# A change to a kernel

A Trainium2 kernel in raw Bass. Each change is traced through the code before it is run; then its result is given, and at the end why.

## The inputs

From the reference program:

~~~python
kernel_name = 'mk_early_fusion_d2_tok_img4096_r4_d87b9f'
~~~

The reference program's inputs, by name, type and shape:

~~~text
x: float32 [16, 128, 64, 2]
txt: float32 [16, 77, 1024]
L0_tok_log_dt: float32 [128, 2]
L0_tok_Lambda: float32 [64, 2]
L0_attn_weight: float32 [1024, 1024]
L0_attn_mask: int32 [1024, 1024]
L0_ffn_w_gate: float32 [512, 1024]
L0_ffn_s_wgate: float32 [512]
L0_ffn_w_up: float32 [512, 1024]
L0_ffn_s_wup: float32 [512]
L0_ffn_w_down: float32 [1024, 512]
L0_ffn_s_wdown: float32 [1024]
L0_ffn_inv_gate: float32 [1024]
L0_ffn_inv_up: float32 [1024]
L0_ffn_inv_inter: float32 [512]
L1_attn_mask: int32 [1024, 1024]
L1_attn_weight: float32 [1024, 1024]
L1_attn_bias: float32 [1024]
L1_ffn_w_up_codes: int32 [2818048]
L1_ffn_w_up_absmax: float32 [44032]
L1_ffn_b_up: float32 [2752]
L1_ffn_w_up_lora_a: float32 [1024, 16]
L1_ffn_w_up_lora_b: float32 [16, 2752]
L1_ffn_w_down_codes: int32 [2818048]
L1_ffn_w_down_absmax: float32 [44032]
L1_ffn_b_down: float32 [1024]
L1_ffn_w_down_lora_a: float32 [2752, 16]
L1_ffn_w_down_lora_b: float32 [16, 1024]
~~~

## The kernel

This version passes the check below. Parts that the changes do not touch are left out, as marked.

~~~python
import math
from contextlib import ExitStack
import numpy as np
import concourse.bass as bass
import concourse.mybir as mybir
F32 = mybir.dt.float32
F16 = mybir.dt.float16
BF16 = mybir.dt.bfloat16
I32 = mybir.dt.int32
ALU = mybir.AluOpType
ACT = mybir.ActivationFunctionType
AX = mybir.AxisListType
P = 128
B, HCH, NST, TXT, D = 16, 128, 64, 77, 1024
TOK_TILES = B * HCH // P
TXT_ROWS = B * TXT
TXT_TILES = -(-TXT_ROWS // P)
TILES = TOK_TILES + TXT_TILES
ROWS = TILES * P
KC = D // P
HALF = 512
# ... lines 22 to 24 left out
HJ = -(-HID // P)
RANK = 16
NFB = 64
TB = 256
BLOCKS = ROWS // TB
XS = 64.0
WS = 1024.0
# ... lines 32 to 47 left out
def semaphores(nc, ctx, prefix):
# ... lines 49 to 57 left out
def mixer(nc, io, h0, keep):
    NA, NB = D // P, P
    G = 16
# ... lines 61 to 63 left out
    with ExitStack() as ctx:
        sb = lambda n, s, d=F32: ctx.enter_context(nc.sbuf_tensor("mix_" + n, s, d))
        sem = semaphores(nc, ctx, "mix_")
# ... lines 67 to 108 left out
        ps = ctx.enter_context(nc.psum_tensor("mix_ps", [P, G, NB], F32))
        loaded, chain, act_done = sem("loaded"), sem("chain"), sem("act_done")
        angle1, angle2, mag2, e2_mag = sem("angle1"), sem("angle2"), sem("mag2"), sem("e2_mag")
        e2_sin, e2_ready, m1_ready, m1u = sem("e2_sin"), sem("e2_ready"), sem("m1_ready"), sem("m1u")
        k_done, k_taken, k_stored, txt_copied = sem("k_done"), sem("k_taken"), sem("k_stored"), sem("txt_copied")
        uv_ready, gchain = sem("uv_ready"), sem("gchain")
        e2_made = sem("e2_made")
# ... lines 116 to 118 left out
        def _(sp):
# ... lines 120 to 123 left out
            nc.sync.dma_start(ldt[:], io["ldt"].unsqueeze(0).to_broadcast([P, 2, HCH])).then_inc(loaded, 16)
            nc.sync.dma_start(cst[:], io["mixc"][:]).then_inc(loaded, 16)
            nc.sync.dma_start(h0[B * HCH:ROWS, :], io["txt"][:]).then_inc(txt_copied, 16)
            with sp.Fori(0, STEPS) as g:
                sp.wait_ge(k_taken, g + 2)
                for a in range(NA):
                    nc.sync.dma_start(h0v[:, bass.ds(g * G, G), a, :], ev[a * B:(a + 1) * B]).then_inc(k_stored, 16)
# ... lines 131 to 133 left out
        def _(dve):
# ... lines 135 to 178 left out
            for i, dst in enumerate((X, Y)):
                yv, kv = U[:, 0:HCH // 2].rearrange("p h c -> p (h c)"), V[:, 0:HCH // 2].rearrange("p h c -> p (h c)")
                d2 = dst.rearrange("p h a -> p (h a)")
                link(v.tensor_tensor(yv.rearrange("p (h a) -> p h a", a=NA), dtn[:].unsqueeze(2).to_broadcast([P, HCH, NA]),
                                     pa[:].unsqueeze(1).to_broadcast([P, HCH, NA]), ALU.mult))
                link(v.tensor_scalar(kv, yv, cst[:, i:i + 1], MAGIC, ALU.add, ALU.add))
                link(v.tensor_scalar(kv, kv, MAGIC, None, ALU.subtract))
                link(v.scalar_tensor_tensor(out=d2, in0=yv, scalar=cst[:, i:i + 1], in1=kv, op0=ALU.add, op1=ALU.subtract))
            v.tensor_tensor(er[:], dre[:].unsqueeze(2).to_broadcast([P, HCH, NA]),
                            pa[:].unsqueeze(1).to_broadcast([P, HCH, NA]), ALU.mult).then_inc(angle1, 1)
# ... lines 189 to 192 left out
            link(v.scalar_tensor_tensor(out=fl(cr[:]), in0=fl(cr[:]), scalar=-2.0, in1=fl(em[:]), op0=ALU.mult, op1=ALU.add))
            link(v.tensor_tensor(ci[:], ex[:], sn[:, 0:2], ALU.mult))
            link(v.tensor_scalar(tmp[:], ci[:, 1], lam[:, 1:2], None, ALU.mult))
            link(v.scalar_tensor_tensor(out=xr[:], in0=cr[:, 1], scalar=lam[:, 0:1], in1=tmp[:], op0=ALU.mult, op1=ALU.subtract))
            link(v.tensor_scalar(tmp[:], ci[:, 1], lam[:, 0:1], None, ALU.mult))
            link(v.scalar_tensor_tensor(out=xi[:], in0=cr[:, 1], scalar=lam[:, 1:2], in1=tmp[:], op0=ALU.mult, op1=ALU.add))
            link(v.tensor_tensor(tmp[:], xr[:], xr[:], ALU.mult))
            link(v.tensor_tensor(mg[:], xi[:], xi[:], ALU.mult))
            link(v.scalar_tensor_tensor(out=mg[:], in0=mg[:], scalar=1e-7, in1=tmp[:], op0=ALU.add, op1=ALU.add))
# ... lines 202 to 204 left out
            link(v.tensor_tensor(fr[:], fr[:], tmp[:], ALU.add))
# ... lines 206 to 208 left out
            link(v.tensor_tensor(fi[:], fi[:], tmp[:], ALU.subtract))
            link(v.tensor_tensor(fi[:], fi[:], mg[:], ALU.mult))
            bc = lambda t: t[:].unsqueeze(2).to_broadcast([P, HCH, B])
            link(v.tensor_tensor(U[:], w[:, 0], bc(fr), ALU.mult))
            link(v.tensor_tensor(tw[:], w[:, 1], bc(fi), ALU.mult))
            link(v.tensor_tensor(U[:], U[:], tw[:], ALU.subtract))
            link(v.tensor_tensor(V[:], w[:, 0], bc(fi), ALU.mult))
            link(v.tensor_tensor(tw[:], w[:, 1], bc(fr), ALU.mult))
            link(v.tensor_tensor(V[:], V[:], tw[:], ALU.add))
# ... lines 218 to 222 left out
            with dve.Fori(0, STEPS) as g:
                hs = bass.ds(g * G, G)
# ... lines 225 to 230 left out
                step(v.tensor_tensor(y2[:], dtn[:, hs].unsqueeze(2).to_broadcast([P, G, NB]),
                                     pb[:].unsqueeze(1).to_broadcast([P, G, NB]), ALU.mult))
                step(v.tensor_scalar(f2(k2), f2(y2), cst[:, 2:3], MAGIC, ALU.add, ALU.add))
                step(v.tensor_scalar(f2(k2), f2(k2), MAGIC, None, ALU.subtract))
                v.scalar_tensor_tensor(out=f2(y2), in0=f2(y2), scalar=cst[:, 2:3], in1=f2(k2),
                                       op0=ALU.add, op1=ALU.subtract).then_inc(angle2, 1)
                dve.wait_ge(k_done, g + 1)
                step(v.tensor_tensor(m2[:], V[:, hs].unsqueeze(2).to_broadcast([P, G, NA, B]),
                                     Y[:, hs].unsqueeze(3).to_broadcast([P, G, NA, B]), ALU.mult))
                dve.wait_ge(m1u, g + 1)
                v.tensor_tensor(m1[:], m1[:], m2[:], ALU.add).then_inc(m1_ready, 1)
                assert c[0] == K
        @blk.scalar
        def _(act):
            act.wait_ge(angle1, 1)
            nc.scalar.activation(sn[:], nt[:], ACT.Sin, scale=TWO_PI)
            nc.scalar.activation(X[:], X[:], ACT.Sin, scale=TWO_PI)
            nc.scalar.activation(Y[:], Y[:], ACT.Sin, scale=TWO_PI)
# ... lines 249 to 251 left out
            with act.Fori(0, STEPS) as g:
# ... lines 253 to 255 left out
                nc.scalar.activation(y2[:], y2[:], ACT.Sin, scale=TWO_PI).then_inc(e2_sin, 1)
                act.wait_ge(k_done, g + 2)
                act.wait_ge(k_stored, g * (NA * 16) + NA * 16)
                nc.scalar.activation(ev[:], ps[:], ACT.Copy).then_inc(k_taken, 1)
        @blk.gpsimd
        def _(pool):
            pool.wait_ge(uv_ready, 1)
            pool.sem_inc(e2_made, 1)
            with pool.Fori(0, STEPS) as g:
                hs = bass.ds(g * G, G)
                pool.wait_ge(e2_made, g + 1)
                nc.gpsimd.tensor_tensor(e2[:], dre[:, hs].unsqueeze(2).to_broadcast([P, G, NB]),
                                        pb[:].unsqueeze(1).to_broadcast([P, G, NB]), ALU.mult).then_inc(mag2, 1)
                pool.wait_ge(k_done, g + 1)
                nc.gpsimd.tensor_tensor(m1[:], U[:, hs].unsqueeze(2).to_broadcast([P, G, NA, B]),
                                        X[:, hs].unsqueeze(3).to_broadcast([P, G, NA, B]), ALU.mult).then_inc(m1u, 1)
# ... lines 272 to 275 left out
        def _(pe):
            pe.sem_inc(k_done, 1)
            with pe.Fori(0, STEPS) as g:
# ... lines 279 to 281 left out
                for h in range(G):
                    last = nc.tensor.matmul(ps[:, h], m1[:, h].rearrange("p a c -> p (a c)"), s2[:, h],
                                            start=True, stop=True)
                last.then_inc(k_done, 1)
def run_steps(eng, tasks):
    lo = min(-off for off, n, _ in tasks)
    hi = max(n - off for off, n, _ in tasks)
    cuts = sorted({c for off, n, _ in tasks for c in (-off, n - off)} | {lo, hi})
    def step(s, active):
        for off, _, do in active:
            do(s + off, (s + off) % 2, (s + off) // 2)
    for a, b in zip(cuts, cuts[1:]):
        active = [x for x in tasks if -x[0] <= a and b <= x[1] - x[0]]
        if a % 2 and a < b:
            step(a, active)
            a += 1
        if (b - a) // 2 >= 2 and a >= 0:
            with eng.Fori(a // 2, b // 2) as i:
                for c in range(2):
                    for off, _, do in active:
                        k, q = divmod(c + off, 2)
                        do(2 * i + (2 * k + q), q, i + k)
            a = b // 2 * 2
        for s in range(a, b):
            step(s, active)
def masked_weights(nc, ctx, name, w_hi, w_lo, w_in, mask_in, ones_blocks, psum, mask, w, phase_sem):
    BW = 32
    NG = D // BW
    part = ctx.enter_context(nc.sbuf_tensor(f"{name}_part", [P, NG], F32))
    on = ctx.enter_context(nc.sbuf_tensor(f"{name}_on", [P, NG], F32))
    sem = lambda n: phase_sem(f"m_{n}")
    loaded, summed, blocks, on_ready, masked, hi_done, lo_done = (
        sem(n) for n in ("w_loaded", "mask_summed", "block_sums", "on_ready", "w_masked", "w_hi_done", "w_lo_done"))
    chunk = lambda t, k: t[:, bass.ds(k, 1), :].rearrange("p o n -> p (o n)")
    def sp_steps(sp):
        sp.sem_inc(lo_done, 1)
        with sp.Fori(0, KC) as k:
            sp.wait_ge(lo_done, k + 1)
            nc.sync.dma_start(mask[:], mask_in[bass.ds(k, 1)].rearrange("o p n -> (o p) n")).then_inc(loaded, 16)
            nc.sync.dma_start(w[:], w_in[bass.ds(k, 1)].rearrange("o p n -> (o p) n")).then_inc(loaded, 16)
    def dve_steps(dve):
        with dve.Fori(0, KC) as k:
            dve.wait_ge(loaded, 32 * k + 32)
            nc.vector.tensor_reduce(part[:], mask[:].rearrange("p (g i) -> p g i", i=BW), AX.X, ALU.add).then_inc(summed, 1)
            dve.wait_ge(blocks, k + 1)
            nc.vector.tensor_scalar(on[:], psum[:, 0:NG], 0.0, WS, ALU.is_gt, ALU.mult).then_inc(on_ready, 1)
            dve.wait_ge(on_ready, k + 1)
            wv = w[:].rearrange("p (g i) -> p g i", i=BW)
            nc.vector.tensor_tensor(wv, wv, on[:].unsqueeze(2).to_broadcast([P, NG, BW]), ALU.mult).then_inc(masked, 1)
            dve.wait_ge(hi_done, k + 1)
            nc.vector.tensor_tensor(chunk(w_lo, k), w[:], chunk(w_hi, k), ALU.subtract).then_inc(lo_done, 1)
    def act_steps(act):
        with act.Fori(0, KC) as k:
            act.wait_ge(masked, k + 1)
            nc.scalar.activation(chunk(w_hi, k), w[:], ACT.Copy).then_inc(hi_done, 1)
    def pe_steps(pe):
        with pe.Fori(0, KC) as k:
            pe.wait_ge(summed, k + 1)
            nc.tensor.matmul(psum[:, 0:NG], ones_blocks[:], part[:], start=True, stop=True).then_inc(blocks, 1)
    return sp_steps, dve_steps, act_steps, pe_steps, lo_done
def projection(nc, io, keep, layer, h_in, h_out, w_in, mask_in, bias_in, codes_in, absmax_in, la_in, lb_in,
               wq_out, is_up, xt_out):
    ident, ones_blocks = keep
    NU, NR = HJ, 6 if xt_out is not None else 4
    with ExitStack() as ctx:
        nm = f"pj{layer}_"
        sb = lambda n, s, d=F32: ctx.enter_context(nc.sbuf_tensor(nm + n, s, d))
        pb = lambda n, s, d=F32: ctx.enter_context(nc.psum_tensor(nm + n, s, d))
        sem = semaphores(nc, ctx, nm)
        two = lambda n, s, d=F32: [sb(f"{n}{i}", s, d) for i in range(2)]
        w_hi, w_lo = sb("w_hi", [P, KC, D], F16), sb("w_lo", [P, KC, D], F16)
        hring = sb("hring", [P, NR, D])
        xn = sb("xn", [P, D])
        xh, xl = two("xh", [P, D], F16), two("xl", [P, D], F16)
        xth, xtl = two("xth", [P, KC, P], F16), two("xtl", [P, KC, P], F16)
        st, mv = two("st", [P, 12]), two("mv", [P, 5])
        mhalf = sb("mhalf", [P, 1])
        bias = sb("bias", [P, D])
# ... lines 360 to 381 stand in the diff
        (lora_zero, lora_hi, lora_parts, pow_const, stats, aggr, var_ready, rstd_ready, xn_ready, hi_ready, lo_ready,
         transposed, xt_ready, mm_done, out_ready, biased, u_ready, rise_lines, fall_lines, rise_part, rise_ready,
         fall_part, fall_ready, shape_ready, scaled, lora_done, wfull, w_hi_ready, w_lo_ready) = (sem(n) for n in (
# ... lines 385 to 393 stand in the diff
        h = lambda i, q: hring[:, bass.ds((i % (NR // 2)) * 2 + q, 1), :].rearrange("p o d -> p (o d)")
        DESCALE = 1.0 / (XS * WS)
        SL = math.sqrt(WS)
        @blk.sync
        def _(sp):
            nc.sync.dma_start(offs[:], io["nf4_offs"][:]).then_inc(consts, 16)
            sp.wait_ge(lora_zero, 1)
            for g in range(3):
                nc.sync.dma_start(la[32 * g:32 * g + RANK], la_in[:]).then_inc(consts, 16)
                nc.sync.dma_start(lb[32 * g:32 * g + RANK], lb_in[:]).then_inc(consts, 16)
            if bias_in is not None:
                nc.sync.dma_start(bias[:], bias_in.unsqueeze(0).to_broadcast([P, D])).then_inc(consts, 16)
            mw[0](sp)
            sp.wait_ge(mw[4], KC + 1)
            for q in range(2):
                sp.sem_inc(h_stored[q], 16 * (NR // 2))
                sp.sem_inc(h_loaded[q], 16)
            def load_rows(t, q, i):
                sp.wait_ge(h_stored[q], 16 * i + 16)
# ... lines 413 to 424 stand in the diff
                else:
                    sp.wait_ge(xn4_ready, t + 1)
                sp.wait_ge(h_stored[q], 16 * i + 16 * (NR // 2))
                nc.sync.dma_start(h_out[bass.ds(t * P, P), :], h(i, q)).then_inc(h_stored[q], 16)
            def store_weights(t, q, i):
                sp.wait_ge(w_lo_ready, t + 2)
# ... lines 431 to 438 stand in the diff
                sp.wait_ge(w_stored[q], 16 * (1 + NU // 2))
                if xt_out is not None:
                    sp.wait_ge(x_stored[q], 16 * (1 + TILES // 2))
# ... lines 442 to 449 stand in the diff
            dve.wait_ge(lora_parts, 1)
            v.tensor_tensor(lah[32:48], la[32:48], lah[32:48], ALU.subtract)
            v.tensor_tensor(lbh[64:80], lb[64:80], lbh[64:80], ALU.subtract).then_inc(lora_parts, 1)
            mw[1](dve)
# ... lines 454 to 460 stand in the diff
            if xt_out is not None:
                dve.sem_inc(lo4_ready, 1)
            def moments(t, q, src, st, mv, s_stats, s_aggr, s_var):
                v.memset(mv[q][:, 4:5], 0.0)
                for half in range(2):
                    last = v.bn_stats(st[q][:, 6 * half:6 * half + 6], src[:, HALF * half:HALF * (half + 1)])
                last.then_inc(s_stats, 1)
                dve.wait_ge(s_stats, t + 1)
                v.memset(mv[q][:, 4:5], 0.0)
                v.bn_aggr(mv[q][:, 0:2], st[q][:]).then_inc(s_aggr, 1)
                dve.wait_ge(s_aggr, t + 1)
                v.tensor_scalar(mv[q][:, 2:3], mv[q][:, 1:2], EPS, XS ** -2, ALU.add, ALU.mult).then_inc(s_var, 1)
            def row_moments(t, q, i):
                dve.wait_ge(h_loaded[q], 16 * i + 32)
                moments(t, q, h(i, q), st, mv, stats, aggr, var_ready)
            def normalise(t, q, i):
                dve.wait_ge(rstd_ready, t + 1)
                dve.wait_ge(lo_ready, t + 1)
                v.tensor_scalar(xn[:], h(i, q), mv[q][:, 0:1], mv[q][:, 3:4], ALU.subtract, ALU.mult).then_inc(xn_ready, 1)
            def low_part(t, q, i):
                dve.wait_ge(hi_ready, t + 1)
# ... lines 482 to 511 stand in the diff
                for half in range(2):
                    cols = h(i, q)[:, HALF * half:HALF * (half + 1)]
                    last = v.scalar_tensor_tensor(out=cols, in0=pO[q][:, half], scalar=DESCALE, in1=cols,
                                                  op0=ALU.mult, op1=ALU.add)
                last.then_inc(out_ready, 1)
            def moments4(t, q, i):
                dve.wait_ge(out_ready, t + 3)
                moments(t, q, h(i, q), st4, mv4, stats4, aggr4, var4)
            def normalise4(t, q, i):
                dve.wait_ge(rstd4, t + 1)
                dve.wait_ge(lo4_ready, t + 1)
                v.tensor_scalar(xn4[:], h(i, q), mv4[q][:, 0:1], mv4[q][:, 3:4], ALU.subtract, ALU.mult).then_inc(xn4_ready, 1)
            def low_part4(t, q, i):
# ... lines 525 to 547 stand in the diff
                act.sem_inc(w_stored[q], 16)
            def copy_transposed(t, q, i):
                act.wait_ge(transposed, t + 3)
                act.wait_ge(mm_done, t + 1)
                A(xth[q][:], pT[0][:], ACT.Copy)
                A(xtl[q][:], pT[1][:], ACT.Copy).then_inc(xt_ready, 1)
            def high_part(t, q, i):
# ... lines 555 to 572 stand in the diff
                A(wq[q][:, 0], wf[:], ACT.Copy).then_inc(w_hi_ready, 1)
            def high_part4(t, q, i):
                act.wait_ge(xn4_ready, t + 1)
                act.wait_ge(transposed4, t + 1)
                A(xh4[:], xn4[:], ACT.Copy).then_inc(hi4_ready, 1)
# ... lines 578 to 589 stand in the diff
            G.memset(mhalf[:], -0.5).then_inc(pow_const, 1)
            pool.wait_ge(pow_const, 1)
            pool.wait_ge(mw[4], KC + 1)
            def inverse_root(t, q, i):
                pool.wait_ge(var_ready, t + 1)
                G.tensor_tensor(mv[q][:, 3:4], mv[q][:, 2:3], mhalf[:], ALU.pow).then_inc(rstd_ready, 1)
            def inverse_root4(t, q, i):
# ... lines 597 to 615 stand in the diff
            mw[3](pe)
            pe.wait_ge(mw[4], KC + 1)
            pe.wait_ge(lora_parts, 2)
            pe.sem_inc(transposed, 2)
            pe.sem_inc(mm_done, 2)
            if xt_out is not None:
                pe.sem_inc(transposed4, 1)
            def turn(src_hi, src_lo):
                for k in range(KC):
                    nc.tensor.transpose(pT[0][:, k], src_hi[:, k * P:(k + 1) * P], ident[:])
                for k in range(KC):
                    last = nc.tensor.transpose(pT[1][:, k], src_lo[:, k * P:(k + 1) * P], ident[:])
                return last
            def transpose_rows(t, q, i):
                pe.wait_ge(lo_ready, t + 2)
# ... lines 631 to 640 stand in the diff
                for k in range(KC):
                    for n, (a, b) in enumerate(((xth, w_hi), (xth, w_lo), (xtl, w_hi))):
                        last = mm(pO[q][:, half], a[q][:, k], b[:, k, cols],
                                  start=(k == 0 and n == 0), stop=(k == KC - 1 and n == 2))
                return last
            def first_half(t, q, i):
                pe.wait_ge(xt_ready, t + 2)
                pe.wait_ge(out_ready, t + 1)
                product(q, 0)
            def lora(t, q, i):
                pe.wait_ge(wfull, t + 1)
                if is_up:
                    for k in range(KC):
                        last = mm(pL[:, k // 4, (k % 4) * P:(k % 4 + 1) * P], lah[:, k * P:(k + 1) * P],
                                  lbh[:, bass.ds(t * P, P)], start=True, stop=True)
                else:
                    for half in range(2):
                        last = mm(pL[:, half], lah[:, bass.ds(t * P, P)], lbh[:, HALF * half:HALF * (half + 1)],
                                  start=True, stop=True)
                last.then_inc(lora_done, 1)
            def second_half(t, q, i):
                product(q, 1).then_inc(mm_done, 1)
            run_steps(pe, [(1, TILES, transpose_rows)] + [(-3, TILES, transpose_rows4)] * (xt_out is not None)
                      + [(0, TILES, first_half), (0, NU, lora), (0, TILES, second_half)])
def swiglu(nc, io, ident, h_in, h_out):
    NR = 8
    with ExitStack() as ctx:
        nm = "ff_"
        sb = lambda n, s, d=F32: ctx.enter_context(nc.sbuf_tensor(nm + n, s, d))
        pb = lambda n, s, d=F32: ctx.enter_context(nc.psum_tensor(nm + n, s, d))
        sem = semaphores(nc, ctx, nm)
        two = lambda n, s, d=F32: [sb(f"{n}{i}", s, d) for i in range(2)]
        hring = sb("hring", [P, NR, D])
        stage = [sb(f"stage{i}", [P, 8 * FI]) for i in range(3)]
        wg, wu, wd = sb("wg", [P, KC, FI], F16), sb("wu", [P, KC, FI], F16), sb("wd", [P, FC, D], F16)
        sg, su, sd = sb("sg", [P, FI]), sb("su", [P, FI]), sb("sd", [P, D])
        ig, iu, ii = sb("ig", [P, D]), sb("iu", [P, D]), sb("ii", [P, FI])
        mhalf = sb("mhalf", [P, 1])
        st, mv = two("st", [P, 12]), two("mv", [P, 5])
        xb = two("xb", [P, D], BF16)
        xsg, xsu = two("xsg", [P, D]), two("xsu", [P, D])
        am = two("am", [P, 2])
        scring = sb("scring", [P, 4, 2])
        sc, iv = two("sc", [P, 2]), two("iv", [P, 2])
        tg, tu = sb("tg", [P, D]), sb("tu", [P, D])
        qg, qu = two("qg", [P, D], F16), two("qu", [P, D], F16)
        qgT, quT = two("qgT", [P, KC, P], F16), two("quT", [P, KC, P], F16)
        gs, us, sl = sb("gs", [P, FI]), sb("us", [P, FI]), sb("sl", [P, FI])
        inter, ib, xi, ti = sb("inter", [P, FI]), sb("ib", [P, FI], BF16), sb("xi", [P, FI]), sb("ti", [P, FI])
        qi, qiT = sb("qi", [P, FI], F16), sb("qiT", [P, FC, P], F16)
        ami, sci, ivi = two("ami", [P, 1]), two("sci", [P, 1]), two("ivi", [P, 1])
        y = sb("y", [P, D])
        pTg, pTu, pTi = pb("pTg", [P, KC, P], F16), pb("pTu", [P, KC, P], F16), pb("pTi", [P, FC, P], F16)
        pG, pU, pD = pb("pG", [P, HALF]), pb("pU", [P, HALF]), pb("pD", [P, 2, HALF])
        h_loaded = [sem(f"h_loaded{i}") for i in range(2)]
        h_stored = [sem(f"h_stored{i}") for i in range(2)]
        w_loaded = [sem(f"w_loaded{i}") for i in range(3)]
        names = ("consts w_ready pow_const stats aggr var_ready rstd_ready xb_ready xsg_ready xsu_ready amax_u amax_g scale "
                 "scale_inv tg_ready tu_ready q_ready turned qT_ready gate_up gate_s up_s silu_ready inter_ready clipped "
                 "xi_ready amax_i scale_i scale_i_inv ti_ready qi_ready turned_i qiT_ready down y_ready out_ready"
                 ).split()
        S = dict(zip(names, (sem(n) for n in names)))
        h = lambda i, q: hring[:, bass.ds((i % (NR // 2)) * 2 + q, 1), :].rearrange("p o d -> p (o d)")
        def scale_of(i, q):
            return scring[:, bass.ds((i % 2) * 2 + q, 1), :].rearrange("p o n -> p (o n)")
        blk = ctx.enter_context(nc.Block())
        N_CONST = 6
        @blk.sync
        def _(sp):
# ... lines 710 to 712 left out
            for dst, src in ((sg, "sg"), (su, "su"), (sd, "sd"), (ig, "ig"), (iu, "iu"), (ii, "ii")):
                nc.sync.dma_start(dst[:], io[src].unsqueeze(0).to_broadcast([P, dst.shape[1]])).then_inc(S["consts"], 16)
# ... lines 715 to 717 left out
            def load_rows(t, q, i):
                sp.wait_ge(h_stored[q], 16 * i + 16)
                sp.wait_ge(h_loaded[q], 16 * i + 16)
                nc.sync.dma_start(h(i, q), h_in[bass.ds(t * P, P), :]).then_inc(h_loaded[q], 16)
            def store_rows(t, q, i):
                sp.wait_ge(S["out_ready"], t + 2)
                sp.wait_ge(h_stored[q], 16 * i + 16 * (NR // 2))
                nc.sync.dma_start(h_out[bass.ds(t * P, P), :], h(i, q)).then_inc(h_stored[q], 16)
            run_steps(sp, [(4, TILES, load_rows), (-3, TILES, store_rows)])
            for q in range(2):
                sp.wait_ge(h_stored[q], 16 * (NR // 2 + TILES // 2))
        @blk.vector
        def _(dve):
# ... lines 731 to 744 left out
            def moments(t, q, i):
                dve.wait_ge(h_loaded[q], 16 * i + 32)
                for half in range(2):
                    last = v.bn_stats(st[q][:, 6 * half:6 * half + 6], h(i, q)[:, HALF * half:HALF * (half + 1)])
                last.then_inc(S["stats"], 1)
# ... lines 750 to 753 left out
                v.tensor_scalar(mv[q][:, 2:3], mv[q][:, 1:2], EPS, None, ALU.add).then_inc(S["var_ready"], 1)
            def normalise(t, q, i):
                dve.wait_ge(S["rstd_ready"], t + 1)
                dve.wait_ge(S["xsu_ready"], t + 1)
                v.tensor_scalar(xb[q][:], h(i, q), mv[q][:, 0:1], mv[q][:, 3:4], ALU.subtract, ALU.mult).then_inc(S["xb_ready"], 1)
# ... lines 759 to 768 left out
            def scales(t, q, i):
# ... lines 770 to 772 left out
                v.tensor_scalar(sc[q][:], am[q][:], 1.0 / QMAX, 1e-8, ALU.mult, ALU.max).then_inc(S["scale"], 1)
                dve.wait_ge(S["scale"], t + 1)
                v.reciprocal(iv[q][:], sc[q][:]).then_inc(S["scale_inv"], 1)
            def quantise(t, q, i):
                dve.wait_ge(S["tg_ready"], t + 3)
                dve.wait_ge(S["turned"], t + 1)
                v.tensor_scalar(qg[q][:], tg[:], MAGIC, QMAX, ALU.subtract, ALU.min)
                dve.wait_ge(S["tu_ready"], t + 3)
                v.tensor_scalar(qu[q][:], tu[:], MAGIC, QMAX, ALU.subtract, ALU.min).then_inc(S["q_ready"], 1)
# ... lines 782 to 805 left out
            def quantise_inter(t, q, i):
                dve.wait_ge(S["ti_ready"], t + 2)
                dve.wait_ge(S["turned_i"], t + 1)
                v.tensor_scalar(qi[:], ti[:], MAGIC, QMAX, ALU.subtract, ALU.min).then_inc(S["qi_ready"], 1)
# ... lines 810 to 823 left out
        def _(act):
            A = nc.scalar.activation
            for n, dst in enumerate((wg, wu, wd)):
                act.wait_ge(w_loaded[n], 16)
                last = A(dst.rearrange("p k n -> p (k n)"), stage[n][:], ACT.Copy)
            last.then_inc(S["w_ready"], 1)
# ... lines 830 to 833 left out
            def to_integers(t, q, i):
                act.wait_ge(S["scale_inv"], t + 1)
                act.wait_ge(S["q_ready"], t + 1)
                A(tg[:], xsg[q][:], ACT.Copy, scale=iv[q][:, 0:1], bias=MAGIC).then_inc(S["tg_ready"], 1)
                A(tu[:], xsu[q][:], ACT.Copy, scale=iv[q][:, 1:2], bias=MAGIC).then_inc(S["tu_ready"], 1)
            def silu(t, q, i):
                act.wait_ge(S["gate_s"], t + 2)
                act.wait_ge(S["inter_ready"], t + 1)
                A(sl[:], gs[:], ACT.Silu).then_inc(S["silu_ready"], 1)
            def to_integers_inter(t, q, i):
                act.wait_ge(S["scale_i_inv"], t + 1)
                act.wait_ge(S["qi_ready"], t + 1)
                A(ti[:], xi[:], ACT.Copy, scale=ivi[q][:], bias=MAGIC).then_inc(S["ti_ready"], 1)
            run_steps(act, [(-2, TILES, to_integers_inter), (2, TILES, to_integers), (-1, TILES, silu)])
        @blk.gpsimd
        def _(pool):
            G = nc.gpsimd
            G.memset(mhalf[:], -0.5).then_inc(S["pow_const"], 1)
# ... lines 852 to 857 left out
            def inverse_root(t, q, i):
                pool.wait_ge(S["var_ready"], t + 1)
                G.tensor_tensor(mv[q][:, 3:4], mv[q][:, 2:3], mhalf[:], ALU.pow).then_inc(S["rstd_ready"], 1)
            def smooth_up(t, q, i):
# ... lines 862 to 864 left out
                G.tensor_tensor(xsu[q][:], xb[q][:], iu[:], ALU.mult).then_inc(S["xsu_ready"], 1)
            def gate_times_up(t, q, i):
# ... lines 867 to 869 left out
                G.tensor_tensor(inter[:], sl[:], us[:], ALU.mult).then_inc(S["inter_ready"], 1)
            def smooth_inter(t, q, i):
                pool.wait_ge(S["clipped"], t + 2)
                pool.wait_ge(S["ti_ready"], t + 1)
                G.tensor_tensor(xi[:], ib[:], ii[:], ALU.mult).then_inc(S["xi_ready"], 1)
            def add_rows(t, q, i):
                pool.wait_ge(S["y_ready"], t + 2)
                G.tensor_tensor(h(i, q), h(i, q), y[:], ALU.add).then_inc(S["out_ready"], 1)
# ... lines 878 to 880 left out
        def _(pe):
# ... lines 882 to 887 left out
            def turn(t, q, i):
                pe.wait_ge(S["q_ready"], t + 2)
                pe.wait_ge(S["qT_ready"], t + 1)
                for src, dst in ((qg, pTg), (qu, pTu)):
                    for k in range(KC):
                        last = nc.tensor.transpose(dst[:, k], src[q][:, k * P:(k + 1) * P], ident[:])
                last.then_inc(S["turned"], 1)
            def turn_inter(t, q, i):
                pe.wait_ge(S["qi_ready"], t + 2)
                pe.wait_ge(S["qiT_ready"], t + 1)
                for k in range(FC):
                    last = nc.tensor.transpose(pTi[:, k], qi[:, k * P:(k + 1) * P], ident[:])
                last.then_inc(S["turned_i"], 1)
            def gate_and_up(t, q, i):
# ... lines 902 to 906 left out
                for k in range(KC):
                    last = mm(pU[:], quT[q][:, k], wu[:, k], start=(k == 0), stop=(k == KC - 1))
                last.then_inc(S["gate_up"], 1)
            def down_product(t, q, i):
                pe.wait_ge(S["qiT_ready"], t + 2)
                pe.wait_ge(S["y_ready"], t + 1)
                for half in range(2):
                    for k in range(FC):
                        last = mm(pD[:, half], qiT[:, k], wd[:, k, HALF * half:HALF * (half + 1)],
                                  start=(k == 0), stop=(k == FC - 1))
                last.then_inc(S["down"], 1)
            run_steps(pe, [(1, TILES, turn), (-2, TILES, turn_inter), (0, TILES, gate_and_up), (-2, TILES, down_product)])
def nf4_forward(nc, io, h_in, out, xt_in, wup_in, wdn_in):
    TT = TB // P
    with ExitStack() as ctx:
        nm = "nf_"
        sb = lambda n, s, d=F32: ctx.enter_context(nc.sbuf_tensor(nm + n, s, d))
        pb = lambda n, s, d=F32: ctx.enter_context(nc.psum_tensor(nm + n, s, d))
        sem = semaphores(nc, ctx, nm)
# ... lines 926 to 935 left out
        consts = sem("consts_loaded")
        up_loaded, dn_loaded = ([sem(f"{n}_loaded{i}") for i in range(2)] for n in ("up", "dn"))
        xt_loaded = [sem(f"xt_loaded{i}") for i in range(2)]
        hr_loaded = [sem(f"hr_loaded{i}") for i in range(2 * TT)]
        hr_stored = [sem(f"hr_stored{i}") for i in range(2 * TT)]
        up_done, relu_ready, hi_ready, lo_ready, down_done, y_done, biased, y_out, bias_ready = (sem(n) for n in (
# ... lines 942 to 945 left out
        def _(sp):
            nc.sync.dma_start(bu[:], io["bu"][:]).then_inc(consts, 16)
            nc.sync.dma_start(bd[:], io["bd"].unsqueeze(0).to_broadcast([P, D])).then_inc(consts, 16)
# ... lines 949 to 955 left out
            def load_rows(first, u):
                nc.sync.dma_start(hr[:, u], rows(h_in, first, u)).then_inc(hr_loaded[u], 16)
            load_x(0, 0)
            for j in range(HJ):
                for dst, src, done in ((wup, wup_in, up_loaded[j % 2]), (wdn, wdn_in, dn_loaded[j % 2])):
                    if j >= 2:
                        sp.wait_ge(done, 16 * (j // 2))
                    flat = "p s k n -> p (s k n)" if dst is wup else "p s n -> p (s n)"
                    nc.sync.dma_start(dst[:, j].rearrange(flat), src[j * P:(j + 1) * P, :]).then_inc(done, 16)
# ... lines 965 to 967 left out
            def next_x(b, q, i):
                first, = first_rows(b + 2, 1)
# ... lines 970 to 985 left out
        def _(act):
            act.sem_inc(relu_ready, 2)
            act.sem_inc(hi_ready, 1)
            with act.Fori(0, BLOCKS * HJ // 2) as n:
                for q in range(2):
# ... lines 991 to 998 left out
                    nc.scalar.activation(x2h[q][:], r[:], ACT.Copy).then_inc(hi_ready, 1)
        @blk.vector
        def _(dve):
# ... lines 1002 to 1005 left out
            def bias_column(j, q):
                v.tensor_scalar(bj[q][:], bu[:, bass.ds(j, 1)], HS, None, ALU.mult).then_inc(bias_ready, 1)
            def low_part(c, q, next_j):
                dve.wait_ge(hi_ready, c + 2)
                v.tensor_tensor(x2l[q][:], r[:], x2h[q][:], ALU.subtract).then_inc(lo_ready, 1)
                bias_column(next_j, q)
            def take_output(b):
                dve.wait_ge(y_done, b + 1)
                for u in range(2 * TT):
                    dve.wait_ge(biased, 2 * TT * b + u + 1)
                    v.scalar_tensor_tensor(out=hr[:, u], in0=pY[u // 2][u % 2][:], scalar=1.0 / (HS * WS),
                                           in1=hr[:, u], op0=ALU.mult, op1=ALU.add).then_inc(y_out, 1)
# ... lines 1018 to 1035 left out
        def _(pool):
            pool.wait_ge(consts, 32)
            with pool.Fori(0, BLOCKS) as b:
                for u in range(2 * TT):
                    pool.wait_ge(hr_loaded[u], 16 * b + 16)
                    nc.gpsimd.tensor_tensor(hr[:, u], hr[:, u], bd[:, HALF * (u % 2):HALF * (u % 2 + 1)],
                                            ALU.add).then_inc(biased, 1)
        @blk.tensor
        def _(pe):
            mm = nc.tensor.matmul
            pe.sem_inc(down_done, 2)
            def up(b, j, i, q, par):
                pe.wait_ge(relu_ready, HJ * b + j + 1)
                pe.wait_ge(up_loaded[q], 16 * i + 16)
                for k in range(KC):
                    for n, (w, x) in enumerate(((0, 0), (1, 0), (0, 1))):
                        last = mm(pU[q][:, 0:TB].rearrange("p (s n) -> p s n", n=P),
                                  wup[:, bass.ds(j, 1), w, k].rearrange("p o n -> p (o n)"), xt[:, par, :, x, k],
                                  start=(k == 0 and n == 0), stop=(k == KC - 1 and n == 2))
                last.then_inc(up_done, 1)
            def down(b, j, i, q, first=False, final=False):
# ... lines 1057 to 1060 left out
                for s in range(TT):
                    for n, (x, w) in enumerate(((x2h, 0), (x2h, 1), (x2l, 0))):
                        for half in range(2):
                            last = mm(pY[s][half][:], x[q][:, s * P:(s + 1) * P],
                                      wdn[:, bass.ds(j, 1), w, HALF * half:HALF * (half + 1)].rearrange("p o n -> p (o n)"),
                                      start=(first and n == 0), stop=(final and n == 2))
                last.then_inc(down_done, 1)
# ... lines 1068 to 1089 left out
def constants(nc, io, ident, ones_blocks, ident32):
    with ExitStack() as ctx:
        loaded = semaphores(nc, ctx, "const_")("loaded")
        blk = ctx.enter_context(nc.Block())
        @blk.sync
        def _(sp):
            nc.sync.dma_start(ident32[:], io["ident"][:]).then_inc(loaded, 16)
            nc.sync.dma_start(ones_blocks[:], io["ones_blocks"][:]).then_inc(loaded, 16)
# ... lines 1098 to 1102 left out
def build(nc, io, out):
# ... lines 1104 to 1107 left out
    with ExitStack() as ctx:
        ident = ctx.enter_context(nc.sbuf_tensor("ident", [P, P], F16))
        ones_blocks = ctx.enter_context(nc.sbuf_tensor("ones_blocks", [P, P], F32))
        with nc.sbuf_tensor("ident32", [P, P], F32) as ident32:
# ... lines 1112 to 1119 left out
def kernel(**a):
# ... lines 1121 to 1123 left out
    A = {k: np.asarray(v) for k, v in a.items()}
# ... lines 1125 to 1171 left out
~~~

## The check

Each version is built for the chip and then run in the instruction-level simulator with its race detector on. The run must end, and the outputs must be finite and agree with the reference within bounds. A version can fail by a data race, a semaphore race, a deadlock, NaN or inf, wrong values, a read of memory that it has not written, or a refusal by the build. The simulator fills memory that was never written with NaN and refuses most reads of bytes that still belong to an earlier tile.

## Change 1, to the kernel above

~~~diff
--- before.py
+++ after.py
@@ -360,22 +360,24 @@
         pT = [pb(f"pT{i}", [P, KC, P], F16) for i in range(2)]
         pO = [pb(f"pO{i}", [P, 2, HALF]) for i in range(2)]
         pL = pb("pL", [P, 2, HALF])
-        codes, amax, u = two("codes", [P, D], I32), two("amax", [P, D]), two("u", [P, D])
-        ln = [sb(f"ln{i}", [P, D]) for i in range(8)]
+        codes, amax, u = sb("codes", [P, D], I32), two("amax", [P, D]), two("u", [P, D], F16)
+        lines_buf = sb("lines", [P, 2, 8, D])
+        ln = [[lines_buf[:, q, k] for k in range(8)] for q in range(2)]
         offs = sb("offs", [P, 8])
         wf = sb("wf", [P, D])
         wq = two("wq", [P, 2, D], F16)
         lw, rw = (D, HJ * P) if is_up else (HJ * P, D)
         LK = 64 + RANK
-        la, lah = sb("la", [LK, lw]), sb("lah", [LK, lw], F16)
-        lb, lbh = sb("lb", [LK, rw]), sb("lbh", [LK, rw], F16)
+        lah, lbh = sb("lah", [LK, lw], F16), sb("lbh", [LK, rw], F16)
+        la, lb = (lines_buf[0:LK, q].rearrange("p k n -> p (k n)")[:, 0:n] for q, n in ((0, lw), (1, rw)))
         if xt_out is not None:
             xn4, xh4, xl4 = sb("xn4", [P, D]), sb("xh4", [P, D], F16), sb("xl4", [P, D], F16)
             xt4 = two("xt4", [P, 2, KC, P], F16)
             st4, mv4 = two("st4", [P, 12]), two("mv4", [P, 5])
         h_loaded = [sem(f"h_loaded{i}") for i in range(2)]
         h_stored = [sem(f"h_stored{i}") for i in range(2)]
-        c_loaded = [sem(f"codes_loaded{i}") for i in range(2)]
+        c_loaded = sem("codes_loaded")
+        a_loaded = [sem(f"absmax_loaded{i}") for i in range(2)]
         w_stored = [sem(f"nf4_stored{i}") for i in range(2)]
         x_stored = [sem(f"x4_stored{i}") for i in range(2)]
         consts = sem("consts_loaded")
@@ -385,9 +387,9 @@
             "lora_zero lora_hi lora_parts pow_const stats aggr var_ready rstd_ready xn_ready hi_ready lo_ready "
             "transposed xt_ready mm_done out_ready biased u_ready rise_lines fall_lines rise_part rise_ready "
             "fall_part fall_ready shape_ready scaled lora_done wfull w_hi_ready w_lo_ready").split())
-        (stats4, aggr4, var4, rstd4, xn4_ready, hi4_ready, lo4_ready, transposed4, xt4_ready) = (sem(n) for n in (
-            "stats4 aggr4 var4 rstd4 xn4_ready hi4_ready lo4_ready transposed4 xt4_ready").split())
-        mw = masked_weights(nc, ctx, nm + "m", w_hi, w_lo, w_in, mask_in, ones_blocks, pL[:, 0], codes[0], amax[0], sem)
+        (stats4, aggr4, var4, rstd4, xn4_ready, hi4_ready, lo4_ready, transposed4, xt4_ready, xt4_low_ready) = (sem(n) for n in (
+            "stats4 aggr4 var4 rstd4 xn4_ready hi4_ready lo4_ready transposed4 xt4_ready xt4_low_ready").split())
+        mw = masked_weights(nc, ctx, nm + "m", w_hi, w_lo, w_in, mask_in, ones_blocks, pL[:, 0], codes, amax[0], sem)
         blk = ctx.enter_context(nc.Block())
         rise, fall = nf4_lines()
         n_const = 1 + 6 + (bias_in is not None)
@@ -413,12 +415,13 @@
                 sp.wait_ge(h_loaded[q], 16 * i + 16)
                 nc.sync.dma_start(h(i, q), h_in[bass.ds(t * P, P), :]).then_inc(h_loaded[q], 16)
             def load_codes(t, q, i):
-                sp.wait_ge(u_ready, t + 1)
+                sp.wait_ge(u_ready, t + 2)
+                nc.sync.dma_start(codes[:], codes_in[bass.ds(t * P, P), :]).then_inc(c_loaded, 16)
+            def load_absmax(t, q, i):
                 sp.wait_ge(scaled, t + 1)
-                nc.sync.dma_start(codes[q][:], codes_in[bass.ds(t * P, P), :]).then_inc(c_loaded[q], 16)
                 for s in range(2):
                     nc.sync.dma_start(amax[q][NFB * s:NFB * (s + 1)],
-                                      absmax_in[bass.ds(t * 2 + s, 1), :].to_broadcast([NFB, D])).then_inc(c_loaded[q], 16)
+                                      absmax_in[bass.ds(t * 2 + s, 1), :].to_broadcast([NFB, D])).then_inc(a_loaded[q], 16)
             def store_rows(t, q, i):
                 if xt_out is None:
                     sp.wait_ge(out_ready, t + 3)
@@ -431,8 +434,9 @@
                 nc.sync.dma_start(wq_out[bass.ds(t * P, P), :], wq[q].rearrange("p s n -> p (s n)")).then_inc(w_stored[q], 16)
             def store_x(t, q, i):
                 sp.wait_ge(xt4_ready, t + 6)
+                sp.wait_ge(xt4_low_ready, t + 6)
                 nc.sync.dma_start(xt_out[bass.ds(t * P, P), :], xt4[q].rearrange("p s k n -> p (s k n)")).then_inc(x_stored[q], 16)
-            run_steps(sp, [(-1 if xt_out is None else -3, TILES, store_rows), (3, TILES, load_rows), (2, NU, load_codes), (-1, NU, store_weights)]
+            run_steps(sp, [(-1 if xt_out is None else -3, TILES, store_rows), (3, TILES, load_rows), (2, NU, load_codes), (1, NU, load_absmax), (-2, NU, store_weights)]
                       + ([(-3, TILES, store_x)] if xt_out is not None else []))
             for q in range(2):
                 sp.wait_ge(h_stored[q], 16 * (NR // 2 + TILES // 2))
@@ -442,8 +446,8 @@
         @blk.vector
         def _(dve):
             v = nc.vector
-            v.memset(la[:], 0.0)
-            v.memset(lb[:], 0.0).then_inc(lora_zero, 1)
+            v.memset(la, 0.0)
+            v.memset(lb, 0.0).then_inc(lora_zero, 1)
             dve.wait_ge(lora_hi, 1)
             v.tensor_scalar(la[32:48], la[32:48], SL, None, ALU.mult)
             v.tensor_scalar(lb[64:80], lb[64:80], SL, None, ALU.mult).then_inc(lora_parts, 1)
@@ -454,7 +458,7 @@
             dve.sem_inc(lo_ready, 1)
             dve.sem_inc(u_ready, 2)
             dve.sem_inc(scaled, 2)
-            dve.sem_inc(shape_ready, 1)
+            dve.sem_inc(shape_ready, 2)
             dve.sem_inc(wfull, 1)
             dve.sem_inc(w_lo_ready, 1)
             dve.sem_inc(out_ready, 2)
@@ -482,30 +486,30 @@
                 dve.wait_ge(transposed, t + 1)
                 v.tensor_tensor(xl[q][:], xn[:], xh[q][:], ALU.subtract).then_inc(lo_ready, 1)
             def centre_codes(t, q, i):
-                dve.wait_ge(c_loaded[q], 48 * i + 48)
+                dve.wait_ge(c_loaded, 16 * t + 16)
                 dve.wait_ge(rise_lines, t + 1)
                 dve.wait_ge(fall_lines, t + 1)
-                v.tensor_scalar(u[q][:], codes[q][:], -7.0, None, ALU.add).then_inc(u_ready, 1)
+                v.tensor_scalar(u[q][:], codes[:], -7.0, None, ALU.add).then_inc(u_ready, 1)
             def rising(t, q, i):
+                ln_q = ln[q]
                 dve.wait_ge(rise_lines, t + 3)
-                v.tensor_tensor(ln[2][:], ln[2][:], ln[3][:], ALU.add)
-                v.tensor_tensor(ln[0][:], ln[0][:], ln[1][:], ALU.add).then_inc(rise_part, 1)
+                v.tensor_tensor(ln_q[2], ln_q[2], ln_q[3], ALU.add)
+                v.tensor_tensor(ln_q[0], ln_q[0], ln_q[1], ALU.add).then_inc(rise_part, 1)
                 dve.wait_ge(rise_part, t + 1)
-                v.tensor_tensor(ln[0][:], ln[0][:], ln[2][:], ALU.add).then_inc(rise_ready, 1)
+                v.tensor_tensor(ln_q[0], ln_q[0], ln_q[2], ALU.add).then_inc(rise_ready, 1)
             def unpack(t, q, i):
+                ln_q = ln[q]
                 dve.wait_ge(rise_ready, t + 1)
                 dve.wait_ge(fall_ready, t + 1)
-                v.tensor_tensor(ln[0][:], ln[0][:], ln[4][:], ALU.subtract).then_inc(shape_ready, 1)
-                dve.wait_ge(shape_ready, t + 2)
+                v.tensor_tensor(ln_q[0], ln_q[0], ln_q[4], ALU.subtract).then_inc(shape_ready, 1)
+                dve.wait_ge(shape_ready, t + 3)
                 dve.wait_ge(w_lo_ready, t + 1)
-                v.tensor_tensor(wf[:], ln[0][:], amax[q][:], ALU.mult).then_inc(scaled, 1)
+                dve.wait_ge(a_loaded[q], 32 * i + 32)
+                v.tensor_tensor(wf[:], ln_q[0], amax[q][:], ALU.mult).then_inc(scaled, 1)
                 dve.wait_ge(scaled, t + 3)
                 dve.wait_ge(lora_done, t + 1)
                 v.scalar_tensor_tensor(out=wf[:], in0=wf[:], scalar=WS, in1=pL.rearrange("p a n -> p (a n)"),
                                        op0=ALU.mult, op1=ALU.add).then_inc(wfull, 1)
-            def weight_low(t, q, i):
-                dve.wait_ge(w_hi_ready, t + 1)
-                v.tensor_tensor(wq[q][:, 1], wf[:], wq[q][:, 0], ALU.subtract).then_inc(w_lo_ready, 1)
             def add_rows(t, q, i):
                 dve.wait_ge(mm_done, t + 3)
                 dve.wait_ge(biased if bias_in is not None else xn_ready, t + 1)
@@ -525,23 +529,27 @@
                 dve.wait_ge(hi4_ready, t + 1)
                 dve.wait_ge(transposed4, t + 1)
                 v.tensor_tensor(xl4[:], xn4[:], xh4[:], ALU.subtract).then_inc(lo4_ready, 1)
+            def copy_transposed4(t, q, i):
+                dve.wait_ge(transposed4, t + 2)
+                dve.wait_ge(x_stored[q], 16 * i + 16)
+                v.tensor_copy(xt4[q][:, 1], pT[1][:]).then_inc(xt4_low_ready, 1)
             more = xt_out is not None
-            run_steps(dve, [(2, TILES, row_moments)] + [(-2, TILES, moments4)] * more
-                      + [(-1, NU, unpack), (2, TILES, normalise)] + [(-2, TILES, normalise4)] * more
-                      + [(-1, TILES, add_rows), (1, NU, centre_codes), (0, NU, rising), (2, TILES, low_part)] + [(-2, TILES, low_part4)] * more
-                      + [(-1, NU, weight_low)])
+            run_steps(dve, [(2, TILES, row_moments), (-1, NU, rising), (2, TILES, normalise), (-1, TILES, add_rows)]
+                      + [(-2, TILES, moments4)] * more + [(-1, NU, unpack), (1, NU, centre_codes), (2, TILES, low_part)]
+                      + [(-2, TILES, normalise4), (-2, TILES, low_part4), (-3, TILES, copy_transposed4)] * more)
         @blk.scalar
         def _(act):
             A = nc.scalar.activation
             act.wait_ge(consts, 16 * n_const)
-            A(lah[:], la[:], ACT.Copy, scale=SL)
-            A(lbh[:], lb[:], ACT.Copy, scale=SL).then_inc(lora_hi, 1)
+            A(lah[:], la, ACT.Copy, scale=SL)
+            A(lbh[:], lb, ACT.Copy, scale=SL).then_inc(lora_hi, 1)
             mw[2](act)
             act.sem_inc(xt_ready, 1)
             act.sem_inc(rise_lines, 2)
             act.sem_inc(fall_lines, 2)
             if xt_out is not None:
                 act.sem_inc(xt4_ready, 5)
+                act.sem_inc(xt4_low_ready, 5)
                 for q in range(2):
                     act.sem_inc(x_stored[q], 16)
             for q in range(2):
@@ -555,18 +563,18 @@
                 act.wait_ge(xn_ready, t + 1)
                 act.wait_ge(transposed, t + 1)
                 A(xh[q][:], xn[:], ACT.Copy).then_inc(hi_ready, 1)
-            def lines(t, q, side, first, done):
+            def lines(q, side, first, done):
                 for k, (slope, _) in enumerate(side):
-                    last = A(ln[first + k][:], u[q][:], ACT.Relu, scale=slope,
+                    last = A(ln[q][first + k], u[q][:], ACT.Relu, scale=slope,
                              bias=offs[:, first + k:first + k + 1])
                 last.then_inc(done, 1)
             def rise_side(t, q, i):
+                act.wait_ge(scaled, t + 1)
+                lines(q, rise, 0, rise_lines)
+            def fall_side(t, q, i):
                 act.wait_ge(u_ready, t + 3)
-                act.wait_ge(scaled, t + 2)
-                lines(t, q, rise, 0, rise_lines)
-            def fall_side(t, q, i):
                 act.wait_ge(shape_ready, t + 1)
-                lines(t, q, fall, 4, fall_lines)
+                lines(q, fall, 4, fall_lines)
             def weight_high(t, q, i):
                 act.wait_ge(wfull, t + 2)
                 act.wait_ge(w_stored[q], 16 * i + 16)
@@ -578,12 +586,10 @@
             def copy_transposed4(t, q, i):
                 act.wait_ge(transposed4, t + 2)
                 act.wait_ge(x_stored[q], 16 * i + 16)
-                A(xt4[q][:, 0], pT[0][:], ACT.Copy)
-                A(xt4[q][:, 1], pT[1][:], ACT.Copy).then_inc(xt4_ready, 1)
+                A(xt4[q][:, 0], pT[0][:], ACT.Copy).then_inc(xt4_ready, 1)
             more = xt_out is not None
-            run_steps(act, [(1, TILES, copy_transposed)] + [(-3, TILES, copy_transposed4)] * more
-                      + [(0, NU, fall_side), (-1, NU, weight_high), (2, TILES, high_part)] + [(-2, TILES, high_part4)] * more
-                      + [(0, NU, rise_side)])
+            run_steps(act, [(1, TILES, copy_transposed), (0, NU, fall_side), (2, TILES, high_part), (0, NU, rise_side),
+                            (-1, NU, weight_high)] + [(-3, TILES, copy_transposed4), (-2, TILES, high_part4)] * more)
         @blk.gpsimd
         def _(pool):
             G = nc.gpsimd
@@ -597,19 +603,23 @@
                 pool.wait_ge(var4, t + 1)
                 G.tensor_tensor(mv4[q][:, 3:4], mv4[q][:, 2:3], mhalf[:], ALU.pow).then_inc(rstd4, 1)
             def falling(t, q, i):
+                ln_q = ln[q]
                 pool.wait_ge(fall_lines, t + 3)
-                G.tensor_tensor(ln[6][:], ln[6][:], ln[7][:], ALU.add)
-                G.tensor_tensor(ln[4][:], ln[4][:], ln[5][:], ALU.add).then_inc(fall_part, 1)
+                G.tensor_tensor(ln_q[6], ln_q[6], ln_q[7], ALU.add)
+                G.tensor_tensor(ln_q[4], ln_q[4], ln_q[5], ALU.add).then_inc(fall_part, 1)
                 pool.wait_ge(fall_part, t + 1)
-                G.tensor_tensor(ln[4][:], ln[4][:], ln[6][:], ALU.add).then_inc(fall_ready, 1)
+                G.tensor_tensor(ln_q[4], ln_q[4], ln_q[6], ALU.add).then_inc(fall_ready, 1)
+            def weight_low(t, q, i):
+                pool.wait_ge(w_hi_ready, t + 1)
+                G.tensor_tensor(wq[q][:, 1], wf[:], wq[q][:, 0], ALU.subtract).then_inc(w_lo_ready, 1)
             def add_bias(t, q, i):
                 pool.wait_ge(xn_ready, t + 1)
                 G.tensor_tensor(h(i, q), h(i, q), bias[:], ALU.add).then_inc(biased, 1)
             if bias_in is not None:
                 pool.wait_ge(consts, 16 * n_const)
             more = xt_out is not None
-            run_steps(pool, [(2, TILES, inverse_root)] + [(-2, TILES, inverse_root4)] * more
-                      + [(0, NU, falling)] + [(1, TILES, add_bias)] * (bias_in is not None))
+            run_steps(pool, [(2, TILES, inverse_root), (-2, NU, weight_low)] + [(-2, TILES, inverse_root4)] * more
+                      + [(1, TILES, add_bias)] * (bias_in is not None) + [(0, NU, falling)])
         @blk.tensor
         def _(pe):
             mm = nc.tensor.matmul
@@ -631,10 +641,13 @@
                 pe.wait_ge(xt_ready, t + 1)
                 if xt_out is not None:
                     pe.wait_ge(xt4_ready, t + 1)
+                    pe.wait_ge(xt4_low_ready, t + 1)
                 turn(xh[q], xl[q]).then_inc(transposed, 1)
             def transpose_rows4(t, q, i):
                 pe.wait_ge(lo4_ready, t + 2)
                 pe.wait_ge(xt_ready, min(t + 5, TILES) + 1 if isinstance(t, int) else t + 6)
+                pe.wait_ge(xt4_ready, t + 5)
+                pe.wait_ge(xt4_low_ready, t + 5)
                 turn(xh4, xl4).then_inc(transposed4, 1)
             def product(q, half):
                 cols = slice(HALF * half, HALF * (half + 1))
~~~

### Trace

1. The diff, in order.
- Buffers: `codes` single; `u` becomes F16; `lines_buf` [P,2,8,D] replaces eight `ln`; `la`/`lb` become views of it.
- Semaphores: `c_loaded` single, `a_loaded[q]` and `xt4_low_ready` new; `mw` takes `codes`.
- SP: `load_codes` waits `u_ready` t+2; `load_absmax` at offset 1; `store_weights` at -2; `store_x` waits `xt4_low_ready`.
- DVE: `shape_ready` starts at 2; `rising` at -1; `weight_low` removed; `copy_transposed4` added; order changed.
- ACT: `rise_side`/`fall_side` waits changed, only `pT[0]` copied in `copy_transposed4`, order changed.
- Pool: `weight_low` added at -2, order changed.
- PE: extra waits on `xt4_ready` and `xt4_low_ready`.

2. Can the single `codes` be overwritten early? `u_ready` starts at 2, and `centre_codes(t)` raises it to t+3. `load_codes(t)` waits t+2, so `centre_codes(t-1)` has finished: t=0 needs 2, t=1 needs 3, t=10 needs 12. Each load has been waited on (`16*t+16`) before the next is issued, so partial DMA counts cannot mix. The mask use in `mw` ends before `sp.wait_ge(mw[4], KC + 1)`. Nothing remains open here.

3. `amax[q]`: `load_absmax(t)` waits `scaled` t+1. The start is 2, and `unpack(t-2)` brings t+1. The reader waits `a_loaded[q]` at 32i+32, the full count of both DMAs. The next load on that parity cannot start until that read is over.

4. Do the aliases `la`/`lb` collide with the first line writes? `la` lies in `lines_buf[:,0]` and `lb` in `[:,1]`. Their readers are ACT (`lah`, `lbh`) and DVE (the scaling and the two subtracts). The first writer is ACT `fall_side(0)`, which waits `u_ready` 3, posted by `centre_codes(0)` on DVE, behind the subtracts on a queue the Trainium skill calls strict FIFO. ACT's own reads come before `lora_hi`, which DVE waits for ahead of its scaling, so the same `u_ready` wait covers them. `rise_side(0)` follows `fall_side(0)` on ACT. The DMAs into `la` follow `lora_zero`, and the memset covers the same view. A view holds 8*1024 columns. The NF4 phase keeps `wup` and `wdn` resident at about 8 KiB per HJ, so HJ is far below 64 and HJ*128 fits.

5. Reuse of `ln[q]`: `fall_side(t)` waits `shape_ready` t+1, which with start 2 means the subtract in `unpack(t-2)`. That subtract waited `fall_ready`, so slots 4..7 are free. `rise_side(t)` waits `scaled` t+1, meaning the multiply of `unpack(t-2)`, the last reader of slot 0; `rising(t-2)` lies before it on DVE. The removed `u_ready` wait of `rise_side` is covered by `fall_side(t)` earlier in the same step. `unpack(t)` waits `shape_ready` t+3, its own increment: 3 at t=0. `u[q]` is rewritten by `centre_codes(t)` only after both sides of t-2 (counts t+1, start 2).

6. Does F16 `u` lose values? NF4 codes minus 7 are small integers, exact in F16. There is no accumulation.

7. `weight_low` on Pool: all three operands are in SBUF, so no PSUM access arises. It waits `w_hi_ready` t+1. `wq[q][:, 1]` is protected against the store of t-2 through `weight_high`, which waits `w_stored[q]` 16i+16. `wf` is overwritten by `unpack(t)` only at `w_lo_ready` t+1, which is `weight_low(t-1)`. DVE posts the initial 1 and Pool the rest; Pool's first increment depends on `wfull` 2 from DVE, later than that 1, so the increments are ordered.

8. `xt4_low_ready`: ACT adds 5, then DVE adds 1 each. Could the two be unordered? The DVE copy waits `x_stored[q]` ≥ 16, whose first 16 ACT posts after the 5. So the order is fixed. `store_x(t)` waits t+6 on both: copy t done on each engine.

9. PSUM: `pT[0]` and `pT[1]` are 8*128*2 = 2048 B, one bank each, so ACT and DVE reading at once touch different banks. A new `transpose_rows(t)` waits both counts at t+1, meaning copies t-5, the previous rows4. `transpose_rows4(t)` waits t+5, copies t-1, and `xt_ready` t+6, the ordinary copy of t+4 made in the same step. DVE may read PSUM F16 and writes to SBUF.

10. Deadlock, step s=10 with `xt_out`. DVE: `rising(9)` needs ACT step 9; `normalise(12)` needs Pool `inverse_root(12)`, first in Pool's step; `add_rows(9)` needs PE step 9; `moments4(8)`; `unpack(9)` needs `falling(9)` (Pool step 9), `weight_low(8)` (Pool step 10, needing `weight_high(8)` from ACT step 9), `lora(9)` and absmax 9 (SP step 8). `centre_codes(11)` needs codes from SP step 9. `low_part(12)` needs ACT `high_part(12)`, before ACT's wait on `unpack(9)`. `normalise4(8)` needs Pool `inverse_root4(8)`, after `weight_low(8)`. `low_part4(8)` needs ACT's last task, behind `weight_high(9)` and `copy_transposed4(7)`; these need `unpack(9)` and PE rows4(7). PE rows4(7) needs `lo4` of step 9 and ACT's first task. PE `lora(10)` needs `unpack(9)`. SP `load_codes(12)` needs `centre_codes(11)`; `load_absmax(11)` needs `unpack(9)`; `store_weights(8)` needs Pool step 10. No cycle.

11. Ends: for t=0 the starts (2, 2, 2, 1, 5) satisfy every t-1 or t-2 wait. In the tail `min(t + 5, TILES) + 1` is at most TILES+1, reached by the last ordinary copy. `store_weights` and `store_x` each still run once per tile, so the final counts hold.

12. Space: lines add 32 KiB, `codes` and `u` return 8, `la`/`lb` return 4 + HJ/2 KiB. With HJ near 22 the growth is about 9 KiB. Printed buffers: weights 32, ring 24, `xn`/`xh`/`xl`/`xth`/`xtl` 20, bias 4, `codes`/`amax`/`u` 16, lines 64, `wf`/`wq` 12, `lah`/`lbh` about 8, layer-4 buffers 16: near 196 KiB plus about 2 small, against about 208.

13. Every moved access has its wait. The riskiest is the line buffer over `la`/`lb`, closed by `act.wait_ge(u_ready, t + 3)`; next is the split `pT` copy, closed by the two PE waits. The forecast is a pass, with residual doubt over the unprinted HID and space.

Verdict before the run: it passes the check (chance of passing: 85 in 100).

### Result

The version passed the check.

## Why change 1 passed

A near version failed with a data race:

~~~text
PsumBankConflict: PSUM bank conflict (core 0): PE WRITE(pj1_pT1) and the earlier DVE READ(pj1_pT1) both use PSUM bank 1, partitions 0-31, and nothing orders them: the earlier instruction is DVE instruction #1888 and engine PE is only synchronized with DVE instructions through #1887.
Prior Instruction I-4561 : DVE TensorCopy wait:S[pj1_x4_stored1]>=176 out=[dt.float16@pj1_xt41_set+1024:[[2048, 128], [1, 1024]]] in=[dt.float16@pj1_pT1_set:[[1024, 128], [1, 1024]]]  update:S[pj1_xt4_low_ready]++1
[cut]
~~~

From that version to this one:

~~~diff
--- before.py
+++ after.py
@@ -647,4 +647,6 @@
                 pe.wait_ge(lo4_ready, t + 2)
                 pe.wait_ge(xt_ready, min(t + 5, TILES) + 1 if isinstance(t, int) else t + 6)
+                pe.wait_ge(xt4_ready, t + 5)
+                pe.wait_ge(xt4_low_ready, t + 5)
                 turn(xh4, xl4).then_inc(transposed4, 1)
             def product(q, half):
~~~

The riskiest point is the split evacuation of `pT`: DVE now copies `pT[1]`, while `transpose_rows4` on PE refills that bank. Its wait on `lo4_ready` covers `low_part4(t)`, but `copy_transposed4(t-1)` comes right after that on DVE. While ordinary rows remain, `transpose_rows(t+4)`, earlier in the same PE step, waits `xt4_low_ready` at t+5 and so covers copy t-1. With TILES = 16 + 10 = 26 it ends at tile 25, so `transpose_rows4(22)` is the first without that cover.

The near version's message fits exactly: `S[pj1_x4_stored1]>=176` gives i = 10, q = 1, tile 21, and PE is synchronized through DVE #1887 while the copy is #1888. The next PE write is likely `transpose_rows4(22)`. `pe.wait_ge(xt4_low_ready, t + 5)`, start value 5, demands copies 0 to t-1, so it closes this. `pT[0]` was already covered: ACT's copy t-1 precedes `high_part4(t)`, which `low_part4(t)` waits for. The old kernel had both copies on ACT before `high_part4`, so `lo4_ready` covered them.

The rule comes from the message and the PSUM page: two engines on one bank and quadrant must be ordered. The page also counts it an error on hardware; no chip run is shown.

The trace in hindsight. The forecast was right. Step 9 decided it: `transpose_rows4(t)` waits t+5, which is copies up to t-1. It did not show that the ordinary `transpose_rows` wait covers this until tile 25, so that the added line matters only in the last four rows4 tiles. Step 12 and part of step 4 rest on the unprinted HID (HJ near 22 is a guess); the pass settles the space for the build. It also settles step 10: no cycle stopped the simulated run.

To carry over. When one of two PSUM copies moves to another engine, check that a wait of the refilling engine covers that engine's copy, and check the tail, where a sibling task that carried the wait has already ended.
